# A change to a kernel

A Trainium2 kernel in raw Bass. Each change is traced through the code before it is run; then its result is given, and at the end why.

## The inputs

The reference program's inputs, by name, type and shape:

~~~text
L0_attn_x: float32 [4, 1024, 512]
L0_attn_qkv_w: float32 [1536, 512]
L0_attn_qkv_norm_w: float32 [512]
L0_attn_proj_w: float32 [512, 512]
L0_attn_proj_norm_w: float32 [512]
L0_attn_norm_w: float32 [512]
L0_attn_s: float32 [16]
L0_ffn_w_gate: float32 [2048, 512]
L0_ffn_w_up: float32 [2048, 512]
L0_ffn_w_down: float32 [512, 2048]
~~~

## The kernel

This version passes the check below. Parts that the changes do not touch are left out, as marked.

~~~python
import numpy as np
import concourse.bass as bass
from concourse import mybir
F32, F16, U32, I32 = mybir.dt.float32, mybir.dt.float16, mybir.dt.uint32, mybir.dt.int32
ALU = mybir.AluOpType
ACT = mybir.ActivationFunctionType
AX = mybir.AxisListType
P = 128
D = 512
KT = D // P
HEADS, HD = 16, 32
HPG = P // HD
GROUPS = HEADS // HPG
BATCH, SEQ = 4, 1024
TOK = BATCH * SEQ
BLK = 512
TPB = BLK // P
BPB = SEQ // BLK
NBLK = TOK // BLK
HALF = 2 * P
HID = 2048
HT = HID // P
NQ = 4
HPQ = HT // NQ
STEPS = 2 * GROUPS
SMALL = 280
LN_EPS, RMS_EPS, OUT_EPS = 1e-5, float(np.finfo(np.float32).eps), 1e-6
MAGIC = 1.5 * 2.0 ** 23
LEAST = 1e-12
X_SCALE = 2.0 ** 10
H_SCALE = 2.0 ** 9
QKV_SCALE = 2.0 ** -4
SCORE_SCALE = 2.0 ** -20
QL_SCALE = 2.0 ** -24
OUT_UNIT = 2.0 ** 32
class Count:
    def __init__(self, nc, name, per, before=0):
        self.sem, self.per, self.before = nc.alloc_semaphore(name), per, before
    def at(self, blk, k):
        if isinstance(blk, int):
            return self.before + self.per * blk + k
        return blk * self.per + (self.before + k)
def schedule():
    tiles = [[(kind, h) for h in range(HPQ * q, HPQ * (q + 1)) for kind in ("G", "U")] for q in range(NQ)]
    down = [[("D", q, c) for c in range(TPB)] for q in range(NQ)]
    def mix(q):
        return [x for n in range(TPB) for x in (*tiles[q][2 * n:2 * n + 2], down[q - 1][n])]
    fill = iter(tiles[0] + mix(1) + mix(2) + tiles[3] + down[2] + down[3])
    def f(n=1):
        return [next(fill) for _ in range(n)]
    seq = [("V", 0), ("V", 1), ("Q", 0), ("K", 0)]
    for s in range(STEPS):
        after = s == GROUPS
        seq += f() + [("SC", s, 0), ("KT", s)]
        seq += [("NR", 0)] * after + f() + [("ZT", 0)] * after + f()
        seq += [("KV", s), ("O", s, 0)] + [("PJ", 0), ("ZT", 1)] * after + [("SC", s, 1)]
        if s + 1 < STEPS:
            seq += [("Q", s + 1), ("K", s + 1)]
        if s + 1 == STEPS:
            seq += [("ST", 0)]
        seq += f() + [("PJ", 1)] * after + f() + [("O", s, 1)]
        if s + 1 == GROUPS:
            seq += [("V", 2), ("NA", 0), ("V", 3), ("NA", 1)]
    seq += f() + [("TX", 0), ("TX", 1), ("NA", 2)] + f() + [("NA", 3)] + f() + [("TH", 0), ("TH", 1), ("NR", 1)]
    seq += f() + [("ZT", 2), ("ST", 1)] + f() + [("PJ", 2), ("ZT", 3), ("TX", 2), ("TX", 3)]
    seq += f() + [("PJ", 3)] + f() + [("TH", 2), ("TH", 3)] + f()
    assert not list(fill)
    return seq
def with_weights(seq):
    at = {n: [] for n in range(NQ * (2 * HPQ + TPB))}
    for piece, ns in PIECE_FILLS.items():
        at[ns[1]].append(("WB", piece))
        for kind, n in zip(("WA", "WH", "WC"), ns):
            for i in range(4):
                at[n + i // 2].append((kind, piece, i))
    quarters = lambda kind, n: [(kind, n, i) for i in range(4)]
    out, fills = [], 0
    for it in seq:
        out += {("V", 0): quarters("WA", 0) + quarters("WA", 1), ("V", 1): [("WN", 0)],
                ("Q", 0): [("WB", 0)] + quarters("WH", 0) + [("WB", 1)] + quarters("WC", 0) + [("WP", 0)],
                ("K", 0): quarters("WH", 1), ("G", 0): quarters("WC", 1)}.get(it, [])
        if it[0] in ("G", "U", "D"):
            out += sorted(at[fills], key=lambda x: x[1])
            fills += 1
        out.append(it)
    for q in range(NQ):
        for kind, it in (("gate", ("G", HPQ * q)), ("up", ("U", HPQ * q)), ("down", ("D", q, 0))):
            assert out.index(("WC", PIECES.index((kind, q)), 3)) < out.index(it), (kind, q)
    for n in range(2, len(PIECES)):
        assert out.index(("WC", n - 2, 3)) < out.index(("WA", n, 0)), n
    return out
SEQUENCE = schedule()
PIECES = [("gate", 0), ("up", 0), ("gate", 1), ("up", 1), ("down", 0), ("gate", 2), ("up", 2), ("down", 1),
          ("gate", 3), ("up", 3), ("down", 2), ("down", 3)]
PIECE_FILLS = {2: (1, 3, 3), 3: (3, 5, 6), 4: (6, 8, 9), 5: (8, 10, 11), 6: (13, 15, 16), 7: (16, 18, 19),
               8: (21, 23, 24), 9: (25, 27, 28), 10: (30, 32, 33), 11: (35, 37, 38)}
SEQUENCE_0 = with_weights(SEQUENCE)
FIRST_TILES = [("ST", 0), ("TX", 0), ("TX", 1), ("TH", 0), ("TH", 1),
               ("ST", 1), ("TX", 2), ("TX", 3), ("TH", 2), ("TH", 3)]
DVE_PIECES = 5
Y_ADDS = [it for it in SEQUENCE if it[0] in ("D", "PJ")]
POOLED = [it for it in SEQUENCE if it[0] in ("V", "Q", "K", "KT", "KV", "ZT", "PJ", "TX", "TH", "D")]
N_SHARED = 4
assert len(POOLED) % N_SHARED == 0
def build(nc, x, qkv_t, proj_t, gate_t, up_t, down_t, qn_w, on_w, pn_w, s_row, s_part, out, spill):
    def sb(name, shape, dt):
        return nc.alloc_sbuf_tensor(name, shape, dt)
    wg = [sb(f"wg_{n}", [P, KT, HID], F16) for n in ("hi", "lo")]
    wu = [sb(f"wu_{n}", [P, KT, HID], F16) for n in ("hi", "lo")]
    wd = [sb(f"wd_{n}", [P, HT, D], F16) for n in ("hi", "lo")]
# ... lines 111 to 119 left out
    z = [arena[:, 7680 + 256 * n:7936 + 256 * n].bitcast(F16).rearrange("p (k t) -> p k t", k=KT)
         for n in range(2)]
    xt = [sb(f"xt_{n}", [P, KT, BLK], F16) for n in ("hi", "lo")]
    ht = [sb(f"ht_{n}", [P, KT, BLK], F16) for n in ("hi", "lo")]
    xin = sb("xin", [P, 2, D], F32)
    v = [sb(f"v_{n}", [P, 2, D], F16) for n in ("hi", "lo")]
    qb = [sb(f"qb_{n}", [P, 2, HPG, P], F16) for n in ("hi", "lo")]
    kf = [sb(f"kf_{n}", [P, HALF], F16) for n in ("hi", "lo")]
    ql = sb("ql", [P, 2, HALF], F32)
    kl = sb("kl", [P, HALF], F32)
    kt = [sb(f"kt_{n}", [P, HALF], F16) for n in ("hi", "lo")]
    kvm = kl[:, :].rearrange("p (c t) -> p c t", c=2)
    state = sb("state", [P, 2, GROUPS, P], F32)
    state1 = sb("state1", [P, P], F32)
    sm = sb("sm", [P, HPG, P], F32)
    smp = [sb(f"sm_{n}", [P, HPG, P], F16) for n in ("hi", "lo")]
    sg = sb("sg", [P, BLK], F32)
    ramp_diff, ramp, ramp_back = sm[:, 2, :], sm[:, 3, :], sg[:, 0:P]
    x_late = wd[0][:, 3 * HPQ:4 * HPQ, :].rearrange("p i n -> p (i n)").bitcast(F32).rearrange("p (c n) -> p c n", c=2)
    max_row = [x_late[:, n % 8 // 4, P * (n % 4):P * (n % 4 + 1)] for n in range(len(PIECES))]
# ... lines 140 to 148 left out
    def table(*shape):
        start = used[0]
        used[0] += int(np.prod(shape))
        assert used[0] <= SMALL
        flat = small[:, start:used[0]]
        return flat if len(shape) == 1 else flat.rearrange("p (a b) -> p a b", a=shape[0])
# ... lines 155 to 158 left out
    pm = table(16)
# ... lines 160 to 176 left out
    banks = [nc.alloc_psum_tensor(f"bank{n}", [P, 512], F32) for n in range(8)]
    b_gate, b_up, b_sc, b_o = banks[0], banks[1], banks[2], banks[3]
    shared = banks[4:8]
    def bank_of(it):
        return shared[POOLED.index(it) % N_SHARED]
    C = lambda name, per, before=0: Count(nc, name, per, before)
    pe = {k: C("pe_" + k, n, b) for k, n, b in (
        ("V", 4, 0), ("Q", 8, 0), ("K", 8, 0), ("KT", 8, 0), ("KV", 8, 0), ("SC", 16, 0), ("O", 16, 0),
        ("ZT", 4, 1), ("PJ", 4, 0), ("TX", 4, 4), ("TH", 4, 4), ("G", 16, 0), ("U", 16, 0), ("D", 16, 0))}
    ac = {k: C("act_" + k, n, b) for k, n, b in (
        ("V", 4, 0), ("Q", 8, 0), ("K", 8, 0), ("KT", 8, 0), ("SM", 16, 0), ("SQ", 4, 0), ("Z", 4, 0),
        ("TX", 4, 4), ("TH", 4, 4), ("SILU", 16, 1), ("GH", 16, 0))}
    ve = {k: C("dve_" + k, n, b) for k, n, b in (
        ("V", 4, 0), ("Q", 8, 1), ("K", 8, 1), ("KT", 8, 1), ("KVM", 8, 1), ("S1", 8, 0), ("S2", 8, 0),
        ("SM", 16, 1), ("SL", 16, 0), ("OUT", 8, 1), ("SUM", 4, 1), ("U", 2, 0), ("ZN", 4, 0), ("Z", 4, 1),
        ("Y", 20, 21), ("XN", 4, 4), ("H", 4, 4), ("TX", 4, 4), ("TH", 4, 4), ("VAR", 2, 2),
        ("GT", 16, 1), ("GL", 16, 1), ("CHAIN", 12, 12), ("KEEP", 1, 0))}
    po = {k: C("pool_" + k, n, b) for k, n, b in (("RS", 2, 2), ("R", 2, 0))}
    ld_x = [C(f"ld_x{n}", 32) for n in range(2)]
    ld_y, st_y = C("ld_y", 16), C("st_y", 64, 16)
    def sem(name):
        return nc.alloc_semaphore(name)
    ld_qn, ld_on, ld_first = sem("ld_qn"), sem("ld_on"), [sem(f"ld_first{c}") for c in range(TPB)]
    ld_tab, ld_proj = sem("ld_tab"), sem("ld_proj")
    ld_qkv = [sem(f"ld_qkv{n}") for n in range(KT)]
    ld_piece = [sem(f"ld_piece{n}") for n in range(2)]
    s_ident, s_pool, s_arg, s_exp, s_mask, s_tab = (sem(n) for n in (
        "ident", "pool_chain", "exponents", "exp", "masked", "tables"))
    s_pro, s_sum, s_tern, s_red, s_all, s_scale, s_whi, s_ones, s_abs, s_clip, s_spill = (sem(n) for n in (
        "pro_chain", "beta_sum", "ternary", "piece_max", "piece_allmax", "piece_scale", "piece_hi",
        "beta_total", "beta_part", "clipped", "max_spilled"))
    s_wlo = {"dve": sem("piece_lo_dve"), "pool": sem("piece_lo_pool")}
    dram = {"gate": gate_t, "up": up_t, "down": down_t}
    def slot(n):
        return stage[:, n % 2, :, :]
    def piece_parts(n):
        kind, q = PIECES[n]
        if kind == "down":
            return [w[:, HPQ * q:HPQ * (q + 1), :] for w in wd]
        return [w[:, :, 512 * q:512 * (q + 1)] for w in (wg if kind == "gate" else wu)]
    def cut(n):
        return (s_wlo["dve"], n + 1) if n < DVE_PIECES else (s_wlo["pool"], n + 1 - DVE_PIECES)
    def raw(c):
        if c < KT:
            return arena[:, 3 * D * c:3 * D * (c + 1)], wq[:, c, :]
        return arena[:, 6144:8192], wp[:, :, :].rearrange("p k n -> p (k n)")
    def x_tile(blk, c):
        return x_late[:, c % 2, :] if ahead(blk) and c >= 2 else xin[:, c % 2, :]
    def ahead(blk):
        return isinstance(blk, int) and blk < 0
    def shared_free(it, blk, executed):
        order = [i for i in POOLED if i in executed]
        n, at = order.index(it), bank_of(it)
# ... lines 230 to 240 left out
    def tensor_item(e, it, blk, executed):
        kind = it[0]
        if kind in ("V", "Q", "K", "KT", "KV", "ZT", "PJ", "TX", "TH", "D"):
# ... lines 244 to 246 left out
            bank = bank_of(it)
        def products(dst, lhs, rhs, start=True, stop=True):
            for n, (a, b) in enumerate(zip(lhs, rhs)):
                last = e.matmul(dst, a, b, start=start and n == 0, stop=stop and n == len(lhs) - 1)
            return last
        if kind == "V":
            c = it[1]
            e.wait_ge(ve["TH"].sem, ve["TH"].at(blk, c + 1 - 4))
            t = slice(P * c, P * (c + 1))
            products(bank[:, :], [ht[n][:, k, t] for k in range(KT) for n in range(2)],
                     [wq[:, k, 2 * D:3 * D] for k in range(KT) for n in range(2)]).then_inc(pe["V"].sem, 1)
        elif kind in ("Q", "K"):
            s = it[1]
            a, j = divmod(s, GROUPS)
            e.wait_ge(ve["TH"].sem, ve["TH"].at(blk, 2 * a + 2 - 4))
            f = (D if kind == "K" else 0) + P * j
            products(bank[:, 0:HALF], [wq[:, k, f:f + P] for k in range(KT) for n in range(2)],
                     [ht[n][:, k, HALF * a:HALF * (a + 1)] for k in range(KT) for n in range(2)])\
                .then_inc(pe[kind].sem, 1)
        elif kind == "KT":
            s = it[1]
            e.wait_ge(ve["K"].sem, ve["K"].at(blk, s + 1))
            for c in range(2):
                last = e.transpose(bank[:, P * c:P * (c + 1)], kl[:, P * c:P * (c + 1)], ident[:, :])
            last.then_inc(pe["KT"].sem, 1)
        elif kind == "SC":
            _, s, c = it
            e.wait_ge(ve["K"].sem, ve["K"].at(blk, s + 1))
            e.wait_ge(ve["SM"].sem, ve["SM"].at(blk, 2 * s + c))
            t = slice(P * c, P * (c + 1))
            products(b_sc[:, :], [kf[0][:, t], kf[0][:, t], kf[1][:, t]],
                     [qb[n][:, c, :, :] for n in (0, 1, 0)]).then_inc(pe["SC"].sem, 1)
        elif kind == "KV":
            s = it[1]
            j = s % GROUPS
            e.wait_ge(ve["KT"].sem, ve["KT"].at(blk, s + 1))
            e.wait_ge(ve["V"].sem, ve["V"].at(blk, 2 * (s // GROUPS) + 2))
            for c in range(2):
                t, f = slice(P * c, P * (c + 1)), slice(P * j, P * (j + 1))
                last = products(bank[:, t], [kt[0][:, t], kt[0][:, t], kt[1][:, t]],
                                [v[n][:, c, f] for n in (0, 1, 0)])
            last.then_inc(pe["KV"].sem, 1)
        elif kind == "O":
            _, s, c = it
# ... lines 291 to 299 left out
            for h in range(HPG):
                f = slice(P * j + HD * h, P * j + HD * (h + 1))
                last = products(b_o[:, P * c + HD * h:P * c + HD * (h + 1)],
                                [smp[0][:, h, :], smp[0][:, h, :], smp[1][:, h, :]],
                                [v[n][:, c, f] for n in (0, 1, 0)], start=False, stop=h == HPG - 1)
            last.then_inc(pe["O"].sem, 1)
        elif kind == "ZT":
            c = it[1]
            e.wait_ge(ve["ZN"].sem, ve["ZN"].at(blk, c + 1))
            for k in range(KT):
                last = e.transpose(bank[:, P * k:P * (k + 1)], o[:, c % 2, P * k:P * (k + 1)], ident[:, :])
            last.then_inc(pe["ZT"].sem, 1)
        elif kind == "PJ":
            c = it[1]
            if c == 0:
                e.wait_ge(s_tern, KT + 1)
            e.wait_ge(ve["Z"].sem, ve["Z"].at(blk, c + 1))
            products(bank[:, :], [z[n][:, k, :] for k in range(KT) for n in range(2)],
                     [wp[:, k, :] for k in range(KT) for n in range(2)]).then_inc(pe["PJ"].sem, 1)
        elif kind in ("TX", "TH"):
            c = it[1]
            made = ve["XN" if kind == "TX" else "H"]
            e.wait_ge(made.sem, made.at(blk, c + 1))
            for k in range(KT):
                last = e.transpose(bank[:, P * k:P * (k + 1)], x_tile(blk, c)[:, P * k:P * (k + 1)], ident[:, :])
            last.then_inc(pe[kind].sem, 1)
        elif kind in ("G", "U"):
            h = it[1]
            if (kind, h) == ("G", 0):
                e.wait_ge(ve["TX"].sem, ve["TX"].at(blk, 0))
            if h % HPQ == 0:
                e.wait_ge(*cut(PIECES.index(("gate" if kind == "G" else "up", h // HPQ))))
            t = slice(P * h, P * (h + 1))
            w, bank, free = (wg, b_gate, ac["SILU"]) if kind == "G" else (wu, b_up, ve["GT"])
            e.wait_ge(free.sem, free.at(blk, h))
            products(bank[:, :], [w[n][:, k, t] for k in range(KT) for n in (0, 0, 1)],
                     [xt[n][:, k, :] for k in range(KT) for n in (0, 1, 0)]).then_inc(pe[kind].sem, 1)
        elif kind == "D":
            _, q, c = it
            e.wait_ge(ve["GL"].sem, ve["GL"].at(blk, HPQ * (q + 1)))
            if c == 0:
                e.wait_ge(*cut(PIECES.index(("down", q))))
            g, t = gated[q % 2], slice(P * c, P * (c + 1))
            products(bank[:, :], [g[n][:, i, t] for i in range(HPQ) for n in (0, 0, 1)],
                     [wd[n][:, HPQ * q + i, :] for i in range(HPQ) for n in (0, 1, 0)]).then_inc(pe["D"].sem, 1)
    def scalar_item(e, it, blk):
        kind = it[0]
        if kind == "V":
            e.wait_ge(pe["V"].sem, pe["V"].at(blk, it[1] + 1))
            e.activation(v[0][:, it[1] % 2, :], bank_of(it)[:, :], ACT.Copy, scale=QKV_SCALE).then_inc(ac["V"].sem, 1)
        elif kind == "Q":
            e.wait_ge(pe["Q"].sem, pe["Q"].at(blk, it[1] + 1))
            for h in range(HPG):
                r = slice(HD * h, HD * (h + 1))
                last = e.activation(qb[0][r, :, h, :], bank_of(it)[r, 0:HALF].rearrange("p (c t) -> p c t", c=2),
                                    ACT.Copy, scale=QKV_SCALE)
            last.then_inc(ac["Q"].sem, 1)
        elif kind == "K":
            e.wait_ge(pe["K"].sem, pe["K"].at(blk, it[1] + 1))
            e.activation(kf[0][:, :], bank_of(it)[:, 0:HALF], ACT.Copy, scale=QKV_SCALE).then_inc(ac["K"].sem, 1)
        elif kind == "KT":
            e.wait_ge(pe["KT"].sem, pe["KT"].at(blk, it[1] + 1))
            e.activation(kt[0][:, :], bank_of(it)[:, 0:HALF], ACT.Copy).then_inc(ac["KT"].sem, 1)
        elif kind == "SC":
            _, s, c = it
            e.wait_ge(ve["SM"].sem, ve["SM"].at(blk, 2 * s + c + 1))
            e.activation(smp[0][:, :, :], sm[:, :, :], ACT.Copy).then_inc(ac["SM"].sem, 1)
        elif kind == "NA":
            c = it[1]
            e.wait_ge(ve["OUT"].sem, ve["OUT"].at(blk, 4 * (c // 2) + 4))
            e.wait_ge(ve["SUM"].sem, ve["SUM"].at(blk, c))
            e.activation(osq[:, :], o[:, c % 2, :], ACT.Square, accum_out=nrm[:, 0, c % 2:c % 2 + 1])\
                .then_inc(ac["SQ"].sem, 1)
        elif kind == "ZT":
            c = it[1]
            e.wait_ge(pe["ZT"].sem, pe["ZT"].at(blk, c + 1))
            e.activation(z[0][:, :, :], bank_of(it)[:, :].rearrange("p (k t) -> p k t", k=KT), ACT.Copy)\
                .then_inc(ac["Z"].sem, 1)
        elif kind in ("TX", "TH"):
            c = it[1]
            dst, scale = (xt, X_SCALE) if kind == "TX" else (ht, 1.0)
            e.wait_ge(pe[kind].sem, pe[kind].at(blk, c + 1))
            e.activation(dst[0][:, :, P * c:P * (c + 1)], bank_of(it)[:, :].rearrange("p (k t) -> p k t", k=KT),
                         ACT.Copy, scale=scale).then_inc(ac[kind].sem, 1)
        elif kind == "G":
            h = it[1]
            q = h // HPQ
            e.wait_ge(pe["G"].sem, pe["G"].at(blk, h + 1))
            e.wait_ge(ve["GL"].sem, ve["GL"].at(blk, h))
            e.activation(sg[:, :], b_gate[:, :], ACT.Silu, scale=sgate[:, q:q + 1]).then_inc(ac["SILU"].sem, 1)
        elif kind == "U":
            h = it[1]
            q = h // HPQ
            e.wait_ge(ve["GT"].sem, ve["GT"].at(blk, h + 1))
            e.activation(gated[q % 2][0][:, h % HPQ, :], sg[:, :], ACT.Copy).then_inc(ac["GH"].sem, 1)
    chain = [0]
    def vector_item(e, it, blk):
        kind = it[0]
        def lo(dst, src, scale, hi, ready, k):
            e.wait_ge(ready.sem, ready.at(blk, k))
            if scale == 1.0:
                return e.tensor_tensor(dst, src, hi, ALU.subtract)
            return e.scalar_tensor_tensor(out=dst, in0=src, scalar=scale, in1=hi, op0=ALU.mult, op1=ALU.subtract)
        def link(ins):
            chain[0] += 1
            ins.then_inc(ve["CHAIN"].sem, 1)
            e.wait_ge(ve["CHAIN"].sem, ve["CHAIN"].at(blk, chain[0]))
        if kind == "V":
            c = it[1] % 2
            lo(v[1][:, c, :], bank_of(it)[:, :], QKV_SCALE, v[0][:, c, :], ac["V"], it[1] + 1).then_inc(ve["V"].sem, 1)
        elif kind == "Q":
            s = it[1]
            b = bank_of(it)
            for h in range(HPG):
                r = slice(HD * h, HD * (h + 1))
                lo(qb[1][r, :, h, :], b[r, 0:HALF].rearrange("p (c t) -> p c t", c=2), QKV_SCALE,
                   qb[0][r, :, h, :], ac["Q"], s + 1)
            e.tensor_tensor(ql[:, s % 2, :].rearrange("p (c t) -> p c t", c=2),
                            b[:, 0:HALF].rearrange("p (c t) -> p c t", c=2),
                            lam_q[:, s % GROUPS, :].unsqueeze(1).to_broadcast([P, 2, P]), ALU.mult)\
                .then_inc(ve["Q"].sem, 1)
        elif kind == "K":
            s = it[1]
            b = bank_of(it)
            lo(kf[1][:, :], b[:, 0:HALF], QKV_SCALE, kf[0][:, :], ac["K"], s + 1)
            e.tensor_tensor(kl[:, :].rearrange("p (c t) -> p c t", c=2),
                            b[:, 0:HALF].rearrange("p (c t) -> p c t", c=2),
                            lam_k[:, s % GROUPS, :].unsqueeze(1).to_broadcast([P, 2, P]), ALU.mult)\
                .then_inc(ve["K"].sem, 1)
        elif kind == "KT":
            s = it[1]
            lo(kt[1][:, :], bank_of(it)[:, 0:HALF], 1.0, kt[0][:, :], ac["KT"], s + 1).then_inc(ve["KT"].sem, 1)
        elif kind == "SC":
            _, s, c = it
            j, k = s % GROUPS, 2 * s + c + 1
            e.wait_ge(pe["SC"].sem, pe["SC"].at(blk, k))
            e.tensor_tensor(sm[:, :, :], b_sc[:, :].rearrange("p (h t) -> p h t", h=HPG),
                            mask[:, HPG * j:HPG * (j + 1), :], ALU.mult).then_inc(ve["SM"].sem, 1)
            lo(smp[1][:, :, :], sm[:, :, :], 1.0, smp[0][:, :, :], ac["SM"], k).then_inc(ve["SL"].sem, 1)
        elif kind == "KV":
            s = it[1]
            a, j = divmod(s, GROUPS)
            e.wait_ge(pe["KV"].sem, pe["KV"].at(blk, s + 1))
            e.scalar_tensor_tensor(out=kvm, in0=bank_of(it)[:, 0:HALF].rearrange("p (c t) -> p c t", c=2),
                                   scalar=part[:, 5, j:j + 1], in1=diag[:, :].unsqueeze(1).to_broadcast([P, 2, P]),
# ... lines 445 to 451 left out
        elif kind == "O":
# ... lines 453 to 455 left out
            a, j = divmod(s, GROUPS)
            e.wait_ge(pe["O"].sem, pe["O"].at(blk, 2 * s + 2))
            e.wait_ge(pe["ZT"].sem, pe["ZT"].at(blk, 2 * a))
            e.tensor_tensor(o[:, :, P * j:P * (j + 1)].rearrange("p c (h d) -> p c h d", h=HPG),
                            b_o[:, 0:HALF].rearrange("p (c h d) -> p c h d", c=2, h=HPG),
                            head[:, 3, HPG * j:HPG * (j + 1)].unsqueeze(1).unsqueeze(3).to_broadcast([P, 2, HPG, HD]),
                            ALU.mult).then_inc(ve["OUT"].sem, 1)
        elif kind == "NA":
            c = it[1]
            e.wait_ge(ac["SQ"].sem, ac["SQ"].at(blk, c + 1))
            e.tensor_tensor_reduce(out=osq[:, :], in0=osq[:, :], in1=on2_b[:, :], scale=1.0, scalar=0.0,
                                   op0=ALU.mult, op1=ALU.add, accum_out=nrm[:, 1, c % 2:c % 2 + 1])\
# ... lines 468 to 478 left out
        elif kind == "ZT":
            c = it[1]
            lo(z[1][:, :, :], bank_of(it)[:, :].rearrange("p (k t) -> p k t", k=KT), 1.0, z[0][:, :, :],
               ac["Z"], c + 1).then_inc(ve["Z"].sem, 1)
        elif kind in ("PJ", "D"):
            c, k = it[-1], Y_ADDS.index(it)
# ... lines 485 to 488 left out
            e.wait_ge(ve["Y"].sem, ve["Y"].at(blk, k))
            e.scalar_tensor_tensor(out=y[:, c, :], in0=bank_of(it)[:, :],
                                   scalar=beta[:, 8:9] if kind == "PJ" else cd[:, it[1]:it[1] + 1],
                                   in1=y[:, c, :], op0=ALU.mult, op1=ALU.add).then_inc(ve["Y"].sem, 1)
# ... lines 493 to 521 left out
        elif kind == "TH":
            c = it[1]
            lo(ht[1][:, :, P * c:P * (c + 1)], bank_of(it)[:, :].rearrange("p (k t) -> p k t", k=KT), 1.0,
               ht[0][:, :, P * c:P * (c + 1)], ac["TH"], c + 1).then_inc(ve["TH"].sem, 1)
        elif kind == "U":
            h = it[1]
            q = h // HPQ
            e.wait_ge(pe["U"].sem, pe["U"].at(blk, h + 1))
            e.wait_ge(ac["SILU"].sem, ac["SILU"].at(blk, h + 1))
            e.scalar_tensor_tensor(out=sg[:, :], in0=b_up[:, :], scalar=cu[:, q:q + 1], in1=sg[:, :],
                                   op0=ALU.mult, op1=ALU.mult).then_inc(ve["GT"].sem, 1)
            lo(gated[q % 2][1][:, h % HPQ, :], sg[:, :], 1.0, gated[q % 2][0][:, h % HPQ, :], ac["GH"], h + 1)\
                .then_inc(ve["GL"].sem, 1)
    def pool_item(e, it, blk):
        if it[0] == "ST":
            e.wait_ge(ve["VAR"].sem, ve["VAR"].at(blk, it[1] + 1))
            e.tensor_tensor(rs[:, :, :], var_ab[:, 0:2, :], mhalf[:, :].rearrange("p (a b) -> p a b", a=2), ALU.pow)\
                .then_inc(po["RS"].sem, 1)
        elif it[0] == "NR":
            e.wait_ge(ve["U"].sem, ve["U"].at(blk, it[1] + 1))
            e.tensor_tensor(nrm[:, 4, :], nrm[:, 3, :], mhalf[:, 0:2], ALU.pow).then_inc(po["R"].sem, 1)
    def rows(start, n):
        return slice(start, start + n) if isinstance(start, int) else bass.ds(start, n)
    def load_x(e, blk, row, c):
        if ahead(blk):
            e.dma_start(x_tile(blk, c), x[rows(row + P * c, P), :]).then_inc(ld_first[c], 16)
            return
        e.wait_ge(pe["TH"].sem, pe["TH"].at(blk, c - 1))
        e.dma_start(xin[:, c % 2, :], x[rows(row + P * c, P), :]).then_inc(ld_x[c % 2].sem, 16)
    def blocks(e, body):
        body(0)
        with e.Fori(1, NBLK) as blk:
            body(blk)
    with nc.Block() as block:
        @block.sync
        def _(e):
            e.sem_inc(st_y.sem, st_y.before)
            for c in range(TPB):
                load_x(e, -1, 0, c)
            e.dma_start(qn_b[:, :], qn_w.partition_broadcast(P)).then_inc(ld_qn, 16)
            for c in range(KT):
                e.dma_start(raw(c)[0], qkv_t[:, 1536 * c:1536 * (c + 1)]).then_inc(ld_qkv[c], 16)
            def load_piece(n):
                kind, q = PIECES[n]
                if n >= 2:
                    e.wait_ge(*cut(n - 2))
                e.dma_start(slot(n), dram[kind][q, :, :, :]).then_inc(ld_piece[n % 2], 16)
            e.dma_start(raw(KT)[0], proj_t).then_inc(ld_proj, 16)
            def spread_max(n):
                e.wait_ge(s_red, n + 1)
                e.dma_start(spill[n, :], pm[:, n]).then_inc(s_spill, 16)
                e.wait_ge(s_spill, 16 * (n + 1))
                e.dma_start(max_row[n], spill[n, :].partition_broadcast(P)).then_inc(s_all, 16)
            for n in range(2):
                load_piece(n)
            e.dma_start(on2_b[:, :], on_w.partition_broadcast(P)).then_inc(ld_on, 16)
            e.dma_start(op_b[:, :], pn_w.partition_broadcast(P)).then_inc(ld_on, 16)
            def body(blk):
                if isinstance(blk, int):
                    e.wait_ge(s_tern, KT)
                e.wait_ge(st_y.sem, st_y.at(blk, 0))
                e.dma_start(y[:, :, :], x[rows(blk * BLK, BLK), :].rearrange("(c p) n -> p c n", p=P))\
                    .then_inc(ld_y.sem, 16)
                if isinstance(blk, int):
                    for n in range(len(PIECES)):
                        spread_max(n)
                        if n >= 1 and n + 1 < len(PIECES):
                            load_piece(n + 1)
                row = (blk + 1) % NBLK * BLK
                for c in range(TPB):
                    load_x(e, blk, row, c)
                for c in range(TPB):
                    k = max(n for n, it in enumerate(Y_ADDS) if it[-1] == c) + 1
                    e.wait_ge(ve["Y"].sem, ve["Y"].at(blk, k))
                    e.dma_start(out[rows(blk * BLK + P * c, P), :], y[:, c, :]).then_inc(st_y.sem, 16)
            blocks(e, body)
            e.wait_ge(st_y.sem, st_y.at(NBLK, 0))
        @block.gpsimd
        def _(e):
            done = [0]
            def link(ins):
                done[0] += 1
                ins.then_inc(s_pool, 1)
                e.wait_ge(s_pool, done[0])
# ... lines 606 to 625 left out
            for h in range(HEADS):
                last = e.tensor_scalar(mask[:, h, :], ramp_diff, head[:, 0, h:h + 1], head[:, 1, h:h + 1],
                                       ALU.mult, ALU.add)
                if h + 1 == HEADS // 2:
                    pool_item(e, FIRST_TILES[5], -1)
            last.then_inc(s_arg, 1)
            for n in range(2):
                e.memset(qb[n][:, :, :, :].bitcast(U32), 0)
            e.memset(state[:, 0, :, :], 0.0)
            for n in range(NBLK):
                bound = 0.0 if n % BPB == 0 else float(np.finfo(np.float32).max)
                e.memset(keep[:, 0, n:n + 1], -bound)
                e.memset(keep[:, 1, n:n + 1], bound)
            e.wait_ge(s_exp, 1)
            e.affine_select(out=mask[:, :, :], in_=mask[:, :, :], compare_op=ALU.is_ge, fill=0.0, base=0,
                            pattern=[[0, HEADS], [1, P]], channel_multiplier=-1).then_inc(s_mask, 1)
            def body(blk):
                for it in SEQUENCE_0 if isinstance(blk, int) else SEQUENCE:
                    if it[0] == "WP":
                        e.wait_ge(s_clip, KT)
                        w = raw(KT)[0]
                        link(e.tensor_scalar(w, w, beta[:, 5:6], MAGIC, ALU.mult, ALU.add))
                        e.tensor_scalar(w, w, MAGIC + 1.0, MAGIC - 1.0, ALU.min, ALU.max).then_inc(s_clip, 1)
                    elif it[0] == "WC" and it[1] >= DVE_PIECES:
                        _, n, i = it
                        e.wait_ge(s_whi, 4 * n + i + 1)
                        hi_part, lo_part = piece_parts(n)
                        last = e.tensor_tensor(lo_part[:, i, :], slot(n)[:, i, :], hi_part[:, i, :], ALU.subtract)
                        if i == 3:
                            last.then_inc(cut(n)[0], 1)
                    else:
                        pool_item(e, it, blk)
            blocks(e, body)
        @block.scalar
        def _(e):
# ... lines 661 to 663 left out
            def weight_sum(c):
                src, dst = raw(c)
                e.wait_ge(ld_qkv[c] if c < KT else ld_proj, 16)
                e.activation(dst, src, ACT.Abs, accum_out=beta[:, 12 + c:13 + c] if c < KT else beta[:, 1:2])\
                    .then_inc(s_abs, 1)
            def unmagic(c):
                src, dst = raw(c)
                e.wait_ge(s_clip, c + 1)
                e.activation(dst, src, ACT.Copy, bias=-MAGIC).then_inc(s_tern, 1)
            for it in FIRST_TILES[:3]:
                scalar_item(e, it, -1)
# ... lines 675 to 699 left out
            def body(blk):
                for it in SEQUENCE_0 if isinstance(blk, int) else SEQUENCE:
                    if it[0] == "WH":
                        _, n, i = it
                        e.wait_ge(s_scale, n + 1)
                        last = e.activation(piece_parts(n)[0][:, i, :], slot(n)[:, i, :], ACT.Copy, scale=ws[:, n:n + 1])
                        if n >= DVE_PIECES:
                            last = e.activation(slot(n)[:, i, :], slot(n)[:, i, :], ACT.Copy, scale=ws[:, n:n + 1])
                        last.then_inc(s_whi, 1)
                    elif it[0] == "WP":
                        unmagic(KT)
                    scalar_item(e, it, blk)
# ... lines 712 to 727 left out
        def _(e):
            done = [0]
            def link(ins):
                done[0] += 1
                ins.then_inc(s_pro, 1)
                e.wait_ge(s_pro, done[0])
# ... lines 734 to 741 left out
            def power(a, b):
                link(e.tensor_scalar(am[:, a:b], am[:, a:b], LEAST, None, ALU.max))
                link(e.tensor_scalar(p2[:, a:b].bitcast(U32), am[:, a:b].bitcast(U32), 0x7F800000, None, ALU.bitwise_and))
                link(e.reciprocal(ip[:, a:b], p2[:, a:b]))
# ... lines 746 to 752 left out
            link(e.tensor_reduce(beta[:, 15:16], raw(KT - 1)[0], axis=AX.X, op=ALU.add, apply_absolute_value=True))
            e.wait_ge(s_abs, KT - 1)
            e.tensor_reduce(beta[:, 0:1], beta[:, 12:16], axis=AX.X, op=ALU.add).then_inc(s_sum, 1)
            e.wait_ge(s_ones, 1)
            link(e.tensor_scalar(beta[:, 2:3], b_gate[:, 0:1], 1.0 / (3 * D * D), 1e-5, ALU.mult, ALU.max))
            link(e.reciprocal(beta[:, 4:5], beta[:, 2:3]))
            for c in range(KT):
                if c == KT - 1:
                    e.wait_ge(s_ones, 2)
                    link(e.tensor_scalar(beta[:, 3:4], b_up[:, 0:1], 1.0 / (D * D), 1e-5, ALU.mult, ALU.max))
                    link(e.reciprocal(beta[:, 5:6], beta[:, 3:4]))
                w = raw(c)[0]
                link(e.tensor_scalar(w, w, beta[:, 4:5], MAGIC, ALU.mult, ALU.add))
                e.tensor_scalar(w, w, MAGIC + 1.0, MAGIC - 1.0, ALU.min, ALU.max).then_inc(s_clip, 1)
            e.sem_inc(ve["CHAIN"].sem, ve["CHAIN"].before - chain[0])
            link(e.tensor_scalar(beta[:, 6:7], beta[:, 2:3], p2[:, 12:13], 1.0 / H_SCALE, ALU.mult, ALU.mult))
# ... lines 769 to 772 left out
            def weights(it):
# ... lines 774 to 783 left out
                elif it[0] == "WA":
                    i = it[2]
                    e.wait_ge(ld_piece[n % 2], 16 * (n // 2 + 1))
                    if n and i == 0:
                        e.wait_ge(s_red, n)
                    last = e.tensor_reduce(pm4[:, i:i + 1], slot(n)[:, i, :], axis=AX.X, op=ALU.max,
                                           apply_absolute_value=True)
                    if i == 3:
                        link(last)
                        e.tensor_reduce(pm[:, n:n + 1], pm4[:, :], axis=AX.X, op=ALU.max).then_inc(s_red, 1)
                elif it[0] == "WB":
                    e.wait_ge(s_all, 16 * (n + 1))
                    link(e.tensor_reduce(am[:, n:n + 1], max_row[n], axis=AX.X, op=ALU.max))
                    power(n, n + 1)
                    if kind == "gate":
                        e.tensor_scalar(sgate[:, q:q + 1], p2[:, n:n + 1], 2.0 ** -24, None, ALU.mult)
                        e.tensor_scalar(cu[:, q:q + 1], ip[:, n:n + 1], 2.0 ** -29, None, ALU.mult)
                    if kind == "down":
                        g, u = PIECES.index(("gate", q)), PIECES.index(("up", q))
                        link(e.tensor_scalar(cd[:, q:q + 1], p2[:, g:g + 1], p2[:, u:u + 1], None, ALU.mult))
                        e.tensor_scalar(cd[:, q:q + 1], cd[:, q:q + 1], p2[:, n:n + 1], 2.0 ** -9, ALU.mult, ALU.mult)
                    e.tensor_scalar(ws[:, n:n + 1], ip[:, n:n + 1], 2.0 ** 14, None, ALU.mult).then_inc(s_scale, 1)
                elif it[0] == "WC" and n < DVE_PIECES:
                    i = it[2]
                    e.wait_ge(s_whi, 4 * n + i + 1)
                    hi_part, lo_part = piece_parts(n)
                    last = e.scalar_tensor_tensor(out=lo_part[:, i, :], in0=slot(n)[:, i, :], scalar=ws[:, n:n + 1],
                                                  in1=hi_part[:, i, :], op0=ALU.mult, op1=ALU.subtract)
                    if i == 3:
                        last.then_inc(cut(n)[0], 1)
            def body(blk):
                chain[0] = 0
                if not isinstance(blk, int):
                    e.wait_ge(ve["S2"].sem, ve["S2"].at(blk, 0))
                    e.tensor_scalar(state[:, 0, :, :].rearrange("p j n -> p (j n)"),
                                    state[:, 0, :, :].rearrange("p j n -> p (j n)"),
                                    keep[:, 0, bass.ds(blk, 1)], keep[:, 1, bass.ds(blk, 1)], ALU.max, ALU.min)\
                        .then_inc(ve["KEEP"].sem, 1)
                    e.wait_ge(ve["KEEP"].sem, ve["KEEP"].at(blk, 0))
                for it in SEQUENCE_0 if isinstance(blk, int) else SEQUENCE:
                    if it[0][0] == "W":
# ... lines 825 to 829 left out
def kernel(L0_attn_x, L0_attn_qkv_w, L0_attn_qkv_norm_w, L0_attn_proj_w, L0_attn_proj_norm_w,
# ... lines 831 to 833 left out
    def a(t):
        return np.asarray(t)
# ... lines 836 to 849 left out
    aps = [nc.dram_tensor(n, t.shape, mybir.dt.from_np(t.dtype), kind="ExternalInput").ap() for n, t in arrays.items()]
    out = nc.dram_tensor("out", (TOK, D), F32, kind="ExternalOutput").ap()
    spill = nc.dram_tensor("spill", (len(PIECES), P), F32).ap()
# ... lines 853 to 856 left out
~~~

## The check

Each version is built for the chip and then run in the instruction-level simulator with its race detector on. The run must end, and the outputs must be finite and agree with the reference within bounds. A version can fail by a data race, a semaphore race, a deadlock, NaN or inf, wrong values, a read of memory that it has not written, or a refusal by the build. The simulator fills memory that was never written with NaN and refuses most reads of bytes that still belong to an earlier tile. The race detector takes semaphore waits and drains, with what follows from them, as order. Queue order serves between TensorE's matmuls and transposes, except in the row-tile case below; on another engine it does not order a compute instruction's write after an earlier compute instruction's read, whatever the distance. It also counts as data races, when nothing orders them, two engines on one PSUM bank and 32-partition quadrant, reads included; two matmuls from different row tiles of one tiling mode into one bank and quadrant; and two Pool instructions in which different Q7 cores both read or both write the same 16 partitions, the cores being counted from each operand's start partition. A wait on an engine's compute instruction covers its earlier compute instructions. Most reads of SBUF or PSUM bytes last written under another tensor's name are refused, padding included.

## Change 1, to the kernel above

~~~diff
--- before.py
+++ after.py
@@ -48,7 +48,7 @@
     fill = iter(tiles[0] + mix(1) + mix(2) + tiles[3] + down[2] + down[3])
     def f(n=1):
         return [next(fill) for _ in range(n)]
-    seq = [("V", 0), ("V", 1), ("Q", 0), ("K", 0)]
+    seq = [("Q", 0), ("K", 0), ("V", 0), ("V", 1)]
     for s in range(STEPS):
         after = s == GROUPS
         seq += f() + [("SC", s, 0), ("KT", s)]
@@ -69,18 +69,24 @@
 def with_weights(seq):
     at = {n: [] for n in range(NQ * (2 * HPQ + TPB))}
     for piece, ns in PIECE_FILLS.items():
-        at[ns[1]].append(("WB", piece))
-        for kind, n in zip(("WA", "WH", "WC"), ns):
+        load, largest, row, scale, cut_at = ns
+        if load is not None:
+            at[load].append(("WL", piece))
+        at[largest + 1].append(("WS", piece))
+        at[row].append(("WR", piece))
+        at[scale].append(("WB", piece))
+        for kind, n in (("WA", largest), ("WH", cut_at), ("WC", cut_at)):
             for i in range(4):
                 at[n + i // 2].append((kind, piece, i))
+    ORDER = ("WL", "WA", "WS", "WR", "WB", "WH", "WC")
     quarters = lambda kind, n: [(kind, n, i) for i in range(4)]
     out, fills = [], 0
     for it in seq:
-        out += {("V", 0): quarters("WA", 0) + quarters("WA", 1), ("V", 1): [("WN", 0)],
-                ("Q", 0): [("WB", 0)] + quarters("WH", 0) + [("WB", 1)] + quarters("WC", 0) + [("WP", 0)],
-                ("K", 0): quarters("WH", 1), ("G", 0): quarters("WC", 1)}.get(it, [])
+        out += {("Q", 0): quarters("WA", 0) + [("WS", 0), ("WR", 0)] + quarters("WA", 1) + [("WS", 1), ("WR", 1)],
+                ("V", 1): [("WB", 0)] + quarters("WH", 0) + [("WB", 1)] + quarters("WH", 1),
+                ("G", 0): quarters("WC", 0) + [("WP", 0), ("WL", 2)] + quarters("WC", 1) + [("WN", 0)]}.get(it, [])
         if it[0] in ("G", "U", "D"):
-            out += sorted(at[fills], key=lambda x: x[1])
+            out += sorted(at[fills], key=lambda x: (x[1], ORDER.index(x[0])))
             fills += 1
         out.append(it)
     for q in range(NQ):
@@ -92,8 +98,9 @@
 SEQUENCE = schedule()
 PIECES = [("gate", 0), ("up", 0), ("gate", 1), ("up", 1), ("down", 0), ("gate", 2), ("up", 2), ("down", 1),
           ("gate", 3), ("up", 3), ("down", 2), ("down", 3)]
-PIECE_FILLS = {2: (1, 3, 3), 3: (3, 5, 6), 4: (6, 8, 9), 5: (8, 10, 11), 6: (13, 15, 16), 7: (16, 18, 19),
-               8: (21, 23, 24), 9: (25, 27, 28), 10: (30, 32, 33), 11: (35, 37, 38)}
+PIECE_FILLS = {2: (None, 1, 2, 3, 3), 3: (1, 2, 4, 5, 5), 4: (5, 6, 8, 9, 9), 5: (7, 9, 11, 12, 12),
+               6: (11, 13, 15, 16, 16), 7: (15, 16, 18, 19, 19), 8: (19, 22, 24, 25, 25),
+               9: (22, 25, 27, 28, 28), 10: (28, 30, 32, 33, 33), 11: (31, 34, 36, 37, 37)}
 SEQUENCE_0 = with_weights(SEQUENCE)
 FIRST_TILES = [("ST", 0), ("TX", 0), ("TX", 1), ("TH", 0), ("TH", 1),
                ("ST", 1), ("TX", 2), ("TX", 3), ("TH", 2), ("TH", 3)]
@@ -123,11 +130,12 @@
     ht = [sb(f"ht_{n}", [P, KT, BLK], F16) for n in ("hi", "lo")]
     xin = sb("xin", [P, 2, D], F32)
     v = [sb(f"v_{n}", [P, 2, D], F16) for n in ("hi", "lo")]
-    qb = [sb(f"qb_{n}", [P, 2, HPG, P], F16) for n in ("hi", "lo")]
-    kf = [sb(f"kf_{n}", [P, HALF], F16) for n in ("hi", "lo")]
+    q_parts = sb("q_parts", [P, 2, HALF], F16)
+    k_parts = sb("k_parts", [P, 2, HALF], F16)
+    q_stack, k_stack = (sb(n, [3 * HD, HPG, HALF], F16) for n in ("q_stack", "k_stack"))
     ql = sb("ql", [P, 2, HALF], F32)
     kl = sb("kl", [P, HALF], F32)
-    kt = [sb(f"kt_{n}", [P, HALF], F16) for n in ("hi", "lo")]
+    kt = [k_parts[:, n, :] for n in range(2)]
     kvm = kl[:, :].rearrange("p (c t) -> p c t", c=2)
     state = sb("state", [P, 2, GROUPS, P], F32)
     state1 = sb("state1", [P, P], F32)
@@ -184,13 +192,13 @@
         ("V", 4, 0), ("Q", 8, 0), ("K", 8, 0), ("KT", 8, 0), ("KV", 8, 0), ("SC", 16, 0), ("O", 16, 0),
         ("ZT", 4, 1), ("PJ", 4, 0), ("TX", 4, 4), ("TH", 4, 4), ("G", 16, 0), ("U", 16, 0), ("D", 16, 0))}
     ac = {k: C("act_" + k, n, b) for k, n, b in (
-        ("V", 4, 0), ("Q", 8, 0), ("K", 8, 0), ("KT", 8, 0), ("SM", 16, 0), ("SQ", 4, 0), ("Z", 4, 0),
+        ("V", 4, 0), ("Q", 16, 0), ("K", 16, 0), ("KT", 8, 0), ("SM", 16, 0), ("SQ", 4, 0), ("Z", 4, 0),
         ("TX", 4, 4), ("TH", 4, 4), ("SILU", 16, 1), ("GH", 16, 0))}
     ve = {k: C("dve_" + k, n, b) for k, n, b in (
         ("V", 4, 0), ("Q", 8, 1), ("K", 8, 1), ("KT", 8, 1), ("KVM", 8, 1), ("S1", 8, 0), ("S2", 8, 0),
         ("SM", 16, 1), ("SL", 16, 0), ("OUT", 8, 1), ("SUM", 4, 1), ("U", 2, 0), ("ZN", 4, 0), ("Z", 4, 1),
         ("Y", 20, 21), ("XN", 4, 4), ("H", 4, 4), ("TX", 4, 4), ("TH", 4, 4), ("VAR", 2, 2),
-        ("GT", 16, 1), ("GL", 16, 1), ("CHAIN", 12, 12), ("KEEP", 1, 0))}
+        ("GT", 16, 1), ("GL", 16, 1), ("CHAIN", 28, 28), ("KEEP", 1, 0))}
     po = {k: C("pool_" + k, n, b) for k, n, b in (("RS", 2, 2), ("R", 2, 0))}
     ld_x = [C(f"ld_x{n}", 32) for n in range(2)]
     ld_y, st_y = C("ld_y", 16), C("st_y", 64, 16)
@@ -202,9 +210,10 @@
     ld_piece = [sem(f"ld_piece{n}") for n in range(2)]
     s_ident, s_pool, s_arg, s_exp, s_mask, s_tab = (sem(n) for n in (
         "ident", "pool_chain", "exponents", "exp", "masked", "tables"))
-    s_pro, s_sum, s_tern, s_red, s_all, s_scale, s_whi, s_ones, s_abs, s_clip, s_spill = (sem(n) for n in (
-        "pro_chain", "beta_sum", "ternary", "piece_max", "piece_allmax", "piece_scale", "piece_hi",
+    s_pro, s_sum, s_tern, s_red, s_scale, s_whi, s_ones, s_abs, s_clip, s_spill = (sem(n) for n in (
+        "pro_chain", "beta_sum", "ternary", "piece_max", "piece_scale", "piece_hi",
         "beta_total", "beta_part", "clipped", "max_spilled"))
+    s_all = [sem(f"piece_allmax{n}") for n in range(2)]
     s_wlo = {"dve": sem("piece_lo_dve"), "pool": sem("piece_lo_pool")}
     dram = {"gate": gate_t, "up": up_t, "down": down_t}
     def slot(n):
@@ -272,10 +281,12 @@
         elif kind == "SC":
             _, s, c = it
             e.wait_ge(ve["K"].sem, ve["K"].at(blk, s + 1))
+            e.wait_ge(ac["K"].sem, ac["K"].at(blk, 2 * (s + 1)))
             e.wait_ge(ve["SM"].sem, ve["SM"].at(blk, 2 * s + c))
             t = slice(P * c, P * (c + 1))
-            products(b_sc[:, :], [kf[0][:, t], kf[0][:, t], kf[1][:, t]],
-                     [qb[n][:, c, :, :] for n in (0, 1, 0)]).then_inc(pe["SC"].sem, 1)
+            for h in range(HPG):
+                last = e.matmul(b_sc[:, P * h:P * (h + 1)], k_stack[:, h, t], q_stack[:, h, t], start=True, stop=True)
+            last.then_inc(pe["SC"].sem, 1)
         elif kind == "KV":
             s = it[1]
             j = s % GROUPS
@@ -347,19 +358,19 @@
         if kind == "V":
             e.wait_ge(pe["V"].sem, pe["V"].at(blk, it[1] + 1))
             e.activation(v[0][:, it[1] % 2, :], bank_of(it)[:, :], ACT.Copy, scale=QKV_SCALE).then_inc(ac["V"].sem, 1)
-        elif kind == "Q":
-            e.wait_ge(pe["Q"].sem, pe["Q"].at(blk, it[1] + 1))
+        elif kind in ("Q", "K"):
+            parts = q_parts if kind == "Q" else k_parts
+            e.wait_ge(pe[kind].sem, pe[kind].at(blk, it[1] + 1))
+            e.activation(parts[:, 0, :], bank_of(it)[:, 0:HALF], ACT.Copy, scale=QKV_SCALE).then_inc(ac[kind].sem, 1)
+            stack, at = (q_stack, (0, 2)) if kind == "Q" else (k_stack, (0, 1))
+            e.wait_ge(ac[kind].sem, ac[kind].at(blk, 2 * it[1] + 1))
             for h in range(HPG):
-                r = slice(HD * h, HD * (h + 1))
-                last = e.activation(qb[0][r, :, h, :], bank_of(it)[r, 0:HALF].rearrange("p (c t) -> p c t", c=2),
-                                    ACT.Copy, scale=QKV_SCALE)
-            last.then_inc(ac["Q"].sem, 1)
-        elif kind == "K":
-            e.wait_ge(pe["K"].sem, pe["K"].at(blk, it[1] + 1))
-            e.activation(kf[0][:, :], bank_of(it)[:, 0:HALF], ACT.Copy, scale=QKV_SCALE).then_inc(ac["K"].sem, 1)
+                for g in at:
+                    last = e.activation(stack[HD * g:HD * (g + 1), h, :], parts[HD * h:HD * (h + 1), 0, :], ACT.Copy)
+            last.then_inc(ac[kind].sem, 1)
         elif kind == "KT":
             e.wait_ge(pe["KT"].sem, pe["KT"].at(blk, it[1] + 1))
-            e.activation(kt[0][:, :], bank_of(it)[:, 0:HALF], ACT.Copy).then_inc(ac["KT"].sem, 1)
+            e.activation(kt[0], bank_of(it)[:, 0:HALF], ACT.Copy).then_inc(ac["KT"].sem, 1)
         elif kind == "SC":
             _, s, c = it
             e.wait_ge(ve["SM"].sem, ve["SM"].at(blk, 2 * s + c + 1))
@@ -410,10 +421,9 @@
         elif kind == "Q":
             s = it[1]
             b = bank_of(it)
+            link(lo(q_parts[:, 1, :], b[:, 0:HALF], QKV_SCALE, q_parts[:, 0, :], ac["Q"], 2 * s + 1))
             for h in range(HPG):
-                r = slice(HD * h, HD * (h + 1))
-                lo(qb[1][r, :, h, :], b[r, 0:HALF].rearrange("p (c t) -> p c t", c=2), QKV_SCALE,
-                   qb[0][r, :, h, :], ac["Q"], s + 1)
+                e.tensor_copy(q_stack[HD:2 * HD, h, :], q_parts[HD * h:HD * (h + 1), 1, :])
             e.tensor_tensor(ql[:, s % 2, :].rearrange("p (c t) -> p c t", c=2),
                             b[:, 0:HALF].rearrange("p (c t) -> p c t", c=2),
                             lam_q[:, s % GROUPS, :].unsqueeze(1).to_broadcast([P, 2, P]), ALU.mult)\
@@ -421,14 +431,16 @@
         elif kind == "K":
             s = it[1]
             b = bank_of(it)
-            lo(kf[1][:, :], b[:, 0:HALF], QKV_SCALE, kf[0][:, :], ac["K"], s + 1)
+            link(lo(k_parts[:, 1, :], b[:, 0:HALF], QKV_SCALE, k_parts[:, 0, :], ac["K"], 2 * s + 1))
+            for h in range(HPG):
+                e.tensor_copy(k_stack[2 * HD:3 * HD, h, :], k_parts[HD * h:HD * (h + 1), 1, :])
             e.tensor_tensor(kl[:, :].rearrange("p (c t) -> p c t", c=2),
                             b[:, 0:HALF].rearrange("p (c t) -> p c t", c=2),
                             lam_k[:, s % GROUPS, :].unsqueeze(1).to_broadcast([P, 2, P]), ALU.mult)\
                 .then_inc(ve["K"].sem, 1)
         elif kind == "KT":
             s = it[1]
-            lo(kt[1][:, :], bank_of(it)[:, 0:HALF], 1.0, kt[0][:, :], ac["KT"], s + 1).then_inc(ve["KT"].sem, 1)
+            lo(kt[1], bank_of(it)[:, 0:HALF], 1.0, kt[0], ac["KT"], s + 1).then_inc(ve["KT"].sem, 1)
         elif kind == "SC":
             _, s, c = it
             j, k = s % GROUPS, 2 * s + c + 1
@@ -567,11 +579,6 @@
                     e.wait_ge(*cut(n - 2))
                 e.dma_start(slot(n), dram[kind][q, :, :, :]).then_inc(ld_piece[n % 2], 16)
             e.dma_start(raw(KT)[0], proj_t).then_inc(ld_proj, 16)
-            def spread_max(n):
-                e.wait_ge(s_red, n + 1)
-                e.dma_start(spill[n, :], pm[:, n]).then_inc(s_spill, 16)
-                e.wait_ge(s_spill, 16 * (n + 1))
-                e.dma_start(max_row[n], spill[n, :].partition_broadcast(P)).then_inc(s_all, 16)
             for n in range(2):
                 load_piece(n)
             e.dma_start(on2_b[:, :], on_w.partition_broadcast(P)).then_inc(ld_on, 16)
@@ -582,18 +589,25 @@
                 e.wait_ge(st_y.sem, st_y.at(blk, 0))
                 e.dma_start(y[:, :, :], x[rows(blk * BLK, BLK), :].rearrange("(c p) n -> p c n", p=P))\
                     .then_inc(ld_y.sem, 16)
-                if isinstance(blk, int):
-                    for n in range(len(PIECES)):
-                        spread_max(n)
-                        if n >= 1 and n + 1 < len(PIECES):
-                            load_piece(n + 1)
                 row = (blk + 1) % NBLK * BLK
-                for c in range(TPB):
+                for c in range(2):
                     load_x(e, blk, row, c)
-                for c in range(TPB):
-                    k = max(n for n, it in enumerate(Y_ADDS) if it[-1] == c) + 1
-                    e.wait_ge(ve["Y"].sem, ve["Y"].at(blk, k))
-                    e.dma_start(out[rows(blk * BLK + P * c, P), :], y[:, c, :]).then_inc(st_y.sem, 16)
+                for it in SEQUENCE_0 if isinstance(blk, int) else SEQUENCE:
+                    kind, n = it[:2]
+                    if kind == "TH" and n < 2:
+                        load_x(e, blk, row, n + 2)
+                    elif it in Y_ADDS and all(i[-1] != it[-1] for i in Y_ADDS[Y_ADDS.index(it) + 1:]):
+                        c = it[-1]
+                        e.wait_ge(ve["Y"].sem, ve["Y"].at(blk, Y_ADDS.index(it) + 1))
+                        e.dma_start(out[rows(blk * BLK + P * c, P), :], y[:, c, :]).then_inc(st_y.sem, 16)
+                    elif kind == "WL":
+                        load_piece(n)
+                    elif kind == "WS":
+                        e.wait_ge(s_red, n + 1)
+                        e.dma_start(spill[n, :], pm[:, n]).then_inc(s_spill, 16)
+                    elif kind == "WR":
+                        e.wait_ge(s_spill, 16 * (n + 1))
+                        e.dma_start(max_row[n], spill[n, :].partition_broadcast(P)).then_inc(s_all[n % 2], 16)
             blocks(e, body)
             e.wait_ge(st_y.sem, st_y.at(NBLK, 0))
         @block.gpsimd
@@ -629,8 +643,6 @@
                 if h + 1 == HEADS // 2:
                     pool_item(e, FIRST_TILES[5], -1)
             last.then_inc(s_arg, 1)
-            for n in range(2):
-                e.memset(qb[n][:, :, :, :].bitcast(U32), 0)
             e.memset(state[:, 0, :, :], 0.0)
             for n in range(NBLK):
                 bound = 0.0 if n % BPB == 0 else float(np.finfo(np.float32).max)
@@ -792,7 +804,7 @@
                         link(last)
                         e.tensor_reduce(pm[:, n:n + 1], pm4[:, :], axis=AX.X, op=ALU.max).then_inc(s_red, 1)
                 elif it[0] == "WB":
-                    e.wait_ge(s_all, 16 * (n + 1))
+                    e.wait_ge(s_all[n % 2], 16 * (n // 2 + 1))
                     link(e.tensor_reduce(am[:, n:n + 1], max_row[n], axis=AX.X, op=ALU.max))
                     power(n, n + 1)
                     if kind == "gate":
~~~

### Trace

1. Hunks, in order.
   - `schedule`: the head becomes Q0, K0, V0, V1.
   - `with_weights`: new items WL, WS and WR, five-number fills, and a new order around Q0, V1 and G0.
   - `PIECE_FILLS`: new numbers.
   - Buffers: `qb`, `kf` and `kt` give way to `q_parts`, `k_parts`, `q_stack` and `k_stack`; `kt` is a view of `k_parts`.
   - Counts: `ac` Q and K become 16 per block, CHAIN becomes 28.
   - `s_all` is split by parity.
   - TensorE SC: four matmuls of 96 rows.
   - ScalarE and VectorE Q, K and KT: new copies into the stacks.
   - sync: loads, spills and stores follow the sequence.
   - Pool: the memset of `qb` goes.
   - WB: waits on `s_all[n % 2]`.

2. Head order. POOLED starts Q0, K0, V0, V1 on shared banks 0 to 3, then KT0 on bank 0 again. The permutation stays within the first four, so the later bank assignments do not move. `shared_free` is partly left out. Q0 waits TH at `2 - 4`, which is 2 in block 0. KV0 waits `ve["V"]` at 2, and O(0,0) follows KV0 on TensorE, so V arriving later is covered.

3. Fill indices. Fills 0 to 7 are G/U 0 to 3, 8 to 19 mix 1, 20 to 31 mix 2, 32 to 39 the last tiles, 40 to 47 the last D items. The last WC quarter of pieces 2 to 11 falls at fills 4, 6, 10, 13, 17, 20, 26, 29, 34, 38. Their users are at 8, 9, 10, 20, 21, 22, 32, 33, 40, 44. Piece 4 meets its user at fill 10, but the weights are emitted before the item. The first assertion holds. WA of pieces 4 to 11 starts at 6, 9, 13, 16, 22, 25, 30, 34, against WC of n-2 ending at 4, 6, 10, 13, 17, 20, 26, 29. The second assertion holds, and for n = 2 and 3 the WC items stand before G0.

4. Can sync block for ever? WL waits `cut(n - 2)`. WL 4 at fill 5 follows WC 2 (4); WL 5 at 7 follows 6; WL 6 at 11 follows 10; WL 7 at 15 follows 13; WL 8 at 19 follows 17; WL 9 at 22 follows 20; WL 10 at 28 follows 26; WL 11 at 31 follows 29. WL 2 comes after WC 0, and WL 3 at fill 1 after WC 1. WS n waits `s_red` n+1 and stands after WA(n,3) in the sort. Every sync wait names an item earlier in the sequence, and WA stands after its WL. No cycle appears in the printed lines.

5. Can `s_spill` or `s_all` be met by a wrong increment? Each WR n stands before WS n+1: WS 3 at 3, WR 3 at 4, WS 4 at 7, WR 4 at 8, WS 5 at 10, WR 5 at 11, and so on to WS 11 at 35, WR 11 at 36. So one spill is in flight. WR 0 and WR 1 are on separate semaphores. WR n+2 is issued after `s_red` n+3, which VectorE raises in WA n+2. WB n precedes that: WB 2 at 3 against WA 4 at 6; WB 7 at 19 against WA 9 at 25; WB 9 at 28 against WA 11 at 34. The parity count is therefore unambiguous.

6. `max_row` slots. WR 8 rewrites slot 0 after `s_red` 9, behind WB 0. WR 0 overwrites the early x tile 2; `s_red` 1 comes from VectorE after its prologue work. The prologue lines are partly unseen, but TH 3's `lo` waits ScalarE, which waits TensorE. WH 11 writes that part of `wd[0]` after `s_scale` 12, behind WB 11.

7. x loads in sync. Tiles 0 and 1 load at the top; tile 2 follows item TH 0 and waits `pe["TH"]` at 1, tile 3 waits 2. ST 1 stands after TH 1, so no consumer precedes its load. Each Y store waits the last add of its c, fills 44 to 47.

8. Space. Removed: 4096 + 1024 + 1024 = 6144 bytes per partition. Added: 1024 + 1024 + 2048 + 2048 = 6144, the 96-row stacks counted fully. The total is unchanged.

9. SC arithmetic. `k_stack` rows are hi, hi, lo (ScalarE `(0, 1)`, VectorE 64:96). `q_stack` rows are hi, lo, hi (ScalarE `(0, 2)`, VectorE 32:64). The 96-row product gives hi·hi + hi·lo + lo·hi, the old three. Output column block h matches `mask`. Four starts in one bank: the Trainium skill's PSUM page says a start clears bits and not data, and each group is a single matmul, so earlier columns survive. All rows, heads and 256 columns are written, so the lost memset is not needed.

10. Legality of the copies. Inputs start at 0, 32, 64 or 96 and outputs at 0, 32 or 64, each 32 partitions. Every copy has one tensor input, so the hazard that the skill's VectorE page describes for two SBUF inputs in different quadrants does not arise. `kt[0][:, t]` slices a view of the same tensor, so the name matches.

11. Same-engine order on ScalarE: may `kt[0]` be written while the stack copies still read `k_parts[:, 0]`? `ve["K"]` alone does not cover those copies, since `lo` waits only 2s+1. SC(s,0) waits `ac["K"]` at 2(s+1) and stands before KT s on TensorE; ScalarE KT waits `pe["KT"]`. For s = 0: `ac` K reaches 2, then SC, then KT, then the write. The same wait covers ScalarE's reads of `q_parts` before Q s+1.

12. The other reuses.
    - ScalarE K s+1 overwrites `k_parts[:, 0]` after `pe["K"]`, which covers KV s; KV waited `ve["KT"]`.
    - VectorE rewrites `k_parts[:, 1]` in KT after `ac["KT"]`, behind `ve["K"]`, which covers its copies.
    - The stacks at s+1 are written after `pe["Q"]` or `pe["K"]`, behind SC(s,1).
    - At s = 7 and the next block's Q0 the same queue order holds.
    - Shared banks: ScalarE reads the bank once, VectorE after 2s+1, and the later ScalarE copies touch SBUF only.

13. Read after write. ScalarE waits its own count at 2s+1 (1, 9 for s = 4, 15 for s = 7). VectorE's `link` waits CHAIN; the added links are 8 + 8, so 12 + 16 = 28, and the prologue tops up to `before`. SC's waits on `ve["K"]` and `ac["K"]` cover both writers of both stacks.

14. WP and WN move to G0. Raw proj is arena 6144:8192, and `z` lies in its last part. ScalarE's `unmagic(KT)` precedes its SM work, so O and ZT writes come behind it; other arena users are in left-out lines. PJ 0 waits `s_tern` KT+1. WN's body is left out; its old place was V1. On engines without a branch for them, the new W items fall through the printed chains. The head of `weights` is left out.

15. Forecast: a pass. The riskiest new access is ScalarE's write of `kt[0]` over `k_parts[:, 0]`, closed by `e.wait_ge(ac["K"].sem, ac["K"].at(blk, 2 * (s + 1)))` in SC ahead of KT. What remains is unseen: WN's readers, `shared_free` and the arena map; a race would be the first suspect there.

Verdict before the run: it passes the check (chance of passing: 85 in 100).

### Result

The version passed the check.

## Why change 1 passed

A near version failed with a semaphore race:

~~~text
SemaphoreRace: SP (I-79) waits for semaphore $185 max_spilled >= 16, which can be met by SP (I-75) (incremented it to 16) and also by SP (I-77) (incremented it to 32): on hardware the wait may pass after either.
~~~

From that version to this one:

~~~diff
--- before.py
+++ after.py
@@ -83,5 +83,5 @@
     out, fills = [], 0
     for it in seq:
-        out += {("Q", 0): quarters("WA", 0) + [("WS", 0)] + quarters("WA", 1) + [("WS", 1), ("WR", 0), ("WR", 1)],
+        out += {("Q", 0): quarters("WA", 0) + [("WS", 0), ("WR", 0)] + quarters("WA", 1) + [("WS", 1), ("WR", 1)],
                 ("V", 1): [("WB", 0)] + quarters("WH", 0) + [("WB", 1)] + quarters("WH", 1),
                 ("G", 0): quarters("WC", 0) + [("WP", 0), ("WL", 2)] + quarters("WC", 1) + [("WN", 0)]}.get(it, [])
@@ -211,7 +211,8 @@
     s_ident, s_pool, s_arg, s_exp, s_mask, s_tab = (sem(n) for n in (
         "ident", "pool_chain", "exponents", "exp", "masked", "tables"))
-    s_pro, s_sum, s_tern, s_red, s_all, s_scale, s_whi, s_ones, s_abs, s_clip, s_spill = (sem(n) for n in (
-        "pro_chain", "beta_sum", "ternary", "piece_max", "piece_allmax", "piece_scale", "piece_hi",
+    s_pro, s_sum, s_tern, s_red, s_scale, s_whi, s_ones, s_abs, s_clip, s_spill = (sem(n) for n in (
+        "pro_chain", "beta_sum", "ternary", "piece_max", "piece_scale", "piece_hi",
         "beta_total", "beta_part", "clipped", "max_spilled"))
+    s_all = [sem(f"piece_allmax{n}") for n in range(2)]
     s_wlo = {"dve": sem("piece_lo_dve"), "pool": sem("piece_lo_pool")}
     dram = {"gate": gate_t, "up": up_t, "down": down_t}
@@ -607,5 +608,5 @@
                     elif kind == "WR":
                         e.wait_ge(s_spill, 16 * (n + 1))
-                        e.dma_start(max_row[n], spill[n, :].partition_broadcast(P)).then_inc(s_all, 16)
+                        e.dma_start(max_row[n], spill[n, :].partition_broadcast(P)).then_inc(s_all[n % 2], 16)
             blocks(e, body)
             e.wait_ge(st_y.sem, st_y.at(NBLK, 0))
@@ -804,5 +805,5 @@
                         e.tensor_reduce(pm[:, n:n + 1], pm4[:, :], axis=AX.X, op=ALU.max).then_inc(s_red, 1)
                 elif it[0] == "WB":
-                    e.wait_ge(s_all, 16 * (n + 1))
+                    e.wait_ge(s_all[n % 2], 16 * (n // 2 + 1))
                     link(e.tensor_reduce(am[:, n:n + 1], max_row[n], axis=AX.X, op=ALU.max))
                     power(n, n + 1)
~~~

The place most open to failure is the rewritten sync queue. `("WS", n)` starts a spill DMA that adds 16 to `s_spill`, and `("WR", n)` waits for `16 * (n + 1)`.

The near version put `("WS", 0)` and `("WS", 1)` before `("WR", 0)`. Its message names that: the wait for `max_spilled >= 16` (I-79) can be met by I-75 or by I-77. The Trainium skill's DMA page gives the reason: a DMA's increments come from up to 16 engines that finish independently, so two DMAs in flight on one semaphore can fill each other's count.

In the passing version `("WR", 0)` stands directly after `("WS", 0)`. Its wait holds the queue until the count is full, and only then is spill 1 issued. `PIECE_FILLS` keeps that alternation: WS 3 at fill 3, WR 3 at 4, WS 4 at 7, WR 4 at 8. The old `spread_max` gave the same order.

In the near version's order the row loads would have needed their own remedy. There WR 0 and WR 1 may both be in flight before WB 0. One `s_all` would likely leave the wait for 16 ambiguous in that order; the kernel before the change had one `s_all` in the old order and passed. The split `s_all[n % 2]` separates them in either order, and row n+2 is issued only after `s_red` n+3, behind WB n on VectorE.

The trace in hindsight. The forecast was right. Step 5 decided it: "Each WR n stands before WS n+1" is the ordering that the near version lacked, and the step also noted the separate semaphores of the two row loads. Recounted: `s_red` is raised to 9 before WR 8, ScalarE's own waits are 1, 9 and 15 for s = 0, 4 and 7, links are 12 + 16 = 28, and 6144 bytes leave and arrive. Step 11 closed the aliasing of `kt` with `k_parts` through `ac["K"]` at 2(s+1). Steps 2, 6 and 14 leaned on left-out lines: `shared_free`, the VectorE prologue, the arena map and WN's body. The pass settles those doubts for the check, not for the chip.

To carry over. When a spill-and-reload helper is split into separately scheduled items, check that each wait on a shared DMA semaphore stands before the next DMA that increments it, or that this DMA's increment is ordered after the increments that the wait counts, or that DMAs in flight together have separate semaphores.
